# A change to a kernel

A Trainium2 kernel in raw Bass. Each change is traced through the code before it is run; then its result is given, and at the end why.

## The inputs

From the reference program:

~~~python
kernel_name = 'mk_gnn_resnorm_d4_gnn_r8_561e7b'
~~~

The reference program's inputs, by name, type and shape:

~~~text
x: float32 [12500, 16]
src: int32 [412500]
dst: int32 [412500]
edge_attr_16: float32 [412500, 16]
edge_type_8: int32 [412500]
L0_gnn_edge_emb: float32 [8, 256]
L0_gnn_w_ih: float32 [48, 16]
L0_gnn_w_hh: float32 [48, 16]
L0_gnn_b_ih: float32 [48]
L0_gnn_b_hh: float32 [48]
L1_gnn_We: float32 [16, 256]
L1_gnn_be: float32 [256]
L1_gnn_bias: float32 [16]
L2_gnn_W1: float32 [8, 16, 16]
L2_gnn_root1: float32 [16, 16]
L2_gnn_b1: float32 [16]
L2_gnn_W2: float32 [8, 16, 16]
L2_gnn_root2: float32 [16, 16]
L2_gnn_b2: float32 [16]
L3_gnn_W1: float32 [64, 32]
L3_gnn_b1: float32 [64]
L3_gnn_W2: float32 [16, 64]
L3_gnn_b2: float32 [16]
~~~

## The kernel

This version passes the check below. Parts that the changes do not touch are left out, as marked.

~~~python
from contextlib import ExitStack, contextmanager
import concourse.bass as bass
import concourse.mybir as mybir
import numpy as np
F32, I32, BF16 = mybir.dt.float32, mybir.dt.int32, mybir.dt.bfloat16
F16, F8 = mybir.dt.float16, mybir.dt.float8e4
ALU = mybir.AluOpType
ACT = mybir.ActivationFunctionType
AX = mybir.AxisListType
P = 128
N_NODES = 12500
N_EDGES = 412500
D = 16
TYPES = 8
BLOCKS = -(-N_NODES // P)
# ... lines 16 to 19 left out
LOAD_GROUPS = -(-REAL_TILES // P)
# ... lines 21 to 24 left out
Q = 4
QUADS = -(-BLOCKS // Q)
C = 5
# ... lines 28 to 34 left out
NT = GROUPS + 1
BATCH = 10
BATCHES = NT // BATCH
# ... lines 38 to 42 left out
ST_SEL = HOTS * P
ST_KIND = ST_SEL + NT * P
ST_CODE = ST_KIND + NT * 8
# ... lines 46 to 52 stand in the diff
XW = D + ONES
AW = D + 1
X3W = 20
HID = 64
EPS = 1e-5
EVEN = "the count is even, and the loop goes by twos"
# ... lines 59 to 63 left out
    sb = lambda name, shape, dt=F32: ctx.enter_context(nc.sbuf_tensor(name, shape, dt))
    m.src_lo = sb("src_lo", [P, TILES], BF16)
    m.src_hi = sb("src_hi", [P, TILES], BF16)
    m.x = sb("x", [P, BLOCKS, XW])
    m.own48 = sb("own48", [P, BLOCKS + 2, 3, D], BF16)
    m.deg = sb("deg", [P, BLOCKS])
# ... lines 70 to 76 left out
    m.iota = sb("iota", [P, P])
    m.iota_b = sb("iota_b", [P, P], BF16)
# ... lines 79 to 84 left out
    m.zeros = sb("zeros", [P, 384])
    m.steps = sb("steps", [1, BLOCKS + 3], I32)
    m.last = sb("last", [1, BLOCKS], I32)
# ... lines 88 to 107 left out
    sb = lambda name, shape, dt=F32: ctx.enter_context(nc.sbuf_tensor(name, shape, dt))
# ... lines 109 to 123 left out
            def _(sp):
                for s in used:
                    sp.sem_clear(s)
def load_and_constants(nc, m, e, a, tables, rec, spills):
    with ExitStack() as ctx:
        sb = lambda name, shape, dt=F32: ctx.enter_context(nc.sbuf_tensor(name, shape, dt))
        pb = lambda name, shape: ctx.enter_context(nc.psum_tensor(name, shape, F32))
# ... lines 131 to 162 left out
        rows_ready, cols_in_psum, cols_taken, w0_in_psum, ends_ready, ends_in_psum, span_ready, span_in_psum = (
            sem(n) for n in ("rows_ready", "cols_in_psum", "cols_taken", "w0_in_psum", "ends_ready", "ends_in_psum",
                             "span_ready", "span_in_psum"))
        dve_step = sem("dve_step0")
        n_w = [0]
        with nc.Block() as block:
            @block.sync
            def _(sp):
                ids = (a["src"], a["dst"], a["edge_type_8"])
                full = (LOAD_GROUPS - 1) * P * P
# ... lines 173 to 239 left out
            def _(act):
                act.wait_ge(zeros_made, 5)
                for out, in_ in small_loads():
                    act.dma_start(out, in_).then_inc(w_in, 16)
                def group(j):
                    act.wait_ge(cols_in_psum, j + 1)
                    field = lambda n: e.fields[:, bass.ds(j * P, P), n:n + 1].squeeze(2)
                    nc.scalar.copy(src_i[:, bass.ds(j * P, P)], ps_t[0][:, :])
                    nc.scalar.copy(field(3), ps_t[0][:, :])
                    nc.scalar.copy(field(1), ps_t[1][:, :])
                    nc.scalar.activation(field(2), ps_t[2][:, :], ACT.Copy, bias=1.0).then_inc(cols_taken, 1)
                with act.Fori(0, LOAD_GROUPS) as j:
                    group(j)
                act.wait_ge(w_in, 16 * n_w[0])
# ... lines 254 to 411 left out
def sort_pass(nc, m, e, attr, rec, stream, tail):
    with ExitStack() as ctx:
        sb = lambda n, shape, dt=F32: ctx.enter_context(nc.sbuf_tensor(f"sort_{n}", shape, dt))
        pb = lambda n, shape: ctx.enter_context(nc.psum_tensor(f"sort_{n}", shape, F32))
# ... lines 416 to 425 left out
        before = sb("before", [P, Q, C, NT])
# ... lines 427 to 437 left out
        made = sb("made", [P, 2, ST_BYTES // 2], BF16)
        spill_f = sb("spill_f", [1, Q])
# ... lines 440 to 445 stand in the diff
        ps_total = ps_count[:, :, :, HALF * C * NT:HALF * C * NT + HALF * NT].rearrange("p a w (q g) -> p a w q g", q=HALF)
        ps_late_all = pb("ps_late", [P, 512])
# ... lines 448 to 461 stand in the diff
        READY = 4 + 2 * C + Q
        ROW_GROUPS = NT // 4
# ... lines 464 to 484 left out
        with nc.Block() as block:
# ... lines 486 to 575 left out
            def _(act):
# ... lines 577 to 583 left out
                def prepare(n):
# ... lines 585 to 590 left out
                    with act.Fori(i0, i1) as i:
                        for q in range(Q):
                            now = tiles(t0[q] + local(i, i0) * C, C)
# ... lines 594 to 629 left out
            def _(pe):
                mm = nc.tensor.matmul
                def count(a):
                    now = bass.ds(a & 1, 1)
                    pe.wait_ge(hot_made, a + 1)
                    pe.wait_ge(taken, a + 1)
                    for w in range(2):
# ... lines 637 to 639 left out
                        for c in range(C):
                            for later in range(c + 1, C):
                                mm(ps_before[:, now, w, :, later, :].squeeze(1), m.ones_b[:, :], one(c), start=False, stop=True,
                                   skip_group_check=True)
                            last = mm(ps_total[:, now, w, :, :].squeeze(1), m.ones_b[:, :], one(c), start=False, stop=c == C - 1,
                                      skip_group_check=True)
# ... lines 646 to 660 left out
                def turn(b, h):
                    pe.wait_ge(codes_made, b + 1)
                    for n in range(GROUPS_ALL):
                        pe.wait_ge(rows_taken, b * GROUPS_ALL + n + 1)
                        if n == 2 * ROW_GROUPS:
                            pe.wait_ge(sel_t_made, b + 1)
                        if n >= 2 * ROW_GROUPS:
                            pe.sem_inc(pe_passed, 1)
                        for k in range(4):
                            j = 4 * (n % ROW_GROUPS) + k
                            if n < 2 * ROW_GROUPS:
                                what = 1 - n // ROW_GROUPS
                                last = mm(ps_rows[:, n & 1, k, :], code[:, h, what, j:j + 1].to_broadcast([P, P]),
                                          m.ident_h[:, :], start=True, stop=True)
                            else:
# ... lines 676 to 688 stand in the diff
                v.memset(hot_all[:, :, :, :], 0.0)
                v.memset(late_wide[:, :], 0.0)
                v.memset(ring[:, :, :, :, :], 1.0).then_inc(ring_made, 1)
# ... lines 692 to 704 left out
                dve.sem_inc(taken, 2)
                dve.sem_inc(rows_taken, 2)
                dve.sem_inc(built, 2)
                def find(i, n):
                    a = i + n
                    now = bass.ds(a & 1, 1)
                    dve.wait_ge(counted, a + 1)
                    dve.wait_ge(keys_ready, a + 1)
                    shape = [P, 2, HALF * C, NT]
                    v.tensor_tensor(hot_all[:, now, :, 0:HALF * C * NT].squeeze(1).rearrange("p w (k g) -> p w k g", g=NT),
                                    keys[:, place_of(i), :, :].squeeze(1).rearrange("p (w q) c -> p w (q c)", w=2)
                                    .unsqueeze(3).to_broadcast(shape),
                                    row[:, :].unsqueeze(1).unsqueeze(1).to_broadcast(shape), ALU.is_equal).then_inc(hot_made, 1)
                def place(i, n):
                    a = i + n
                    now = bass.ds(a & 1, 1)
# ... lines 721 to 736 left out
                    v.tensor_tensor(base[:, :, :].rearrange("p (w q) g -> p w q g", w=2),
                                    base[:, :, :].rearrange("p (w q) g -> p w q g", w=2),
                                    ps_total[:, now, :, :, :].squeeze(1), ALU.add).then_inc(taken, 1)
# ... lines 740 to 768 left out
                    dve.sem_inc(dve_passed, 1)
# ... lines 770 to 773 left out
                def one_quad(n):
# ... lines 775 to 777 left out
                    v.tensor_scalar(row[:, :], m.iota[:, 0:NT], row_first[:, bass.ds(n, 1)], None, ALU.add)\
                        .then_inc(base_made, 1)
                    dve.wait_ge(base_made, n + 1)
                    find(i0, n)
                    with dve.Fori(i0, i1) as i:
# ... lines 783 to 794 stand in the diff
                    v.tensor_tensor(now[:, ST_KIND:ST_CODE].rearrange("p (j t) -> p j t", t=TYPES),
                                    m.iota[:, 1:1 + TYPES].unsqueeze(1).to_broadcast([P, NT, TYPES]),
                                    recb[:, h, :, D + 3:D + 4].to_broadcast([P, NT, TYPES]), ALU.is_equal, saturate=False)
                    dve.wait_ge(rows_taken, b * GROUPS_ALL + ROW_GROUPS + 2)
                    dve.sem_inc(dve_passed, 1)
                    sel_t = now[:, ST_SELT:ST_SELT + NT * P].rearrange("p (j n) -> p j n", n=P)
                    for js in (slice(0, NT - 1), slice(NT - 1, NT)):
                        last = v.tensor_scalar(sel_t[:, js, :], rows_dst[:, js, 0:P], m.node[:, 0:1], None, ALU.is_equal,
                                               saturate=False)
                    last.then_inc(sel_t_made, 1)
                    hot3 = now[:, 0:GROUPS * SPREAD * P].rearrange("p (j k n) -> p j k n", k=SPREAD, n=P)
                    for w in range(3):
                        js = slice(w * THIRD, (w + 1) * THIRD)
                        dve.wait_ge(rows_taken, b * GROUPS_ALL + ROW_GROUPS + ((w + 1) * THIRD + 3) // 4 + 2)
                        dve.sem_inc(dve_passed, 1)
                        for k in range(SPREAD):
                            v.tensor_scalar(hot3[:, js, k, :], rows_code[:, js, :], m.code_of[:, k:k + 1], None, ALU.is_equal,
                                            saturate=False)
                    v.tensor_scalar(now[:, (HOTS - 1) * P:HOTS * P], rows_code[:, SELF, :], m.code_of[:, 0:1], None,
                                    ALU.is_equal, saturate=False).then_inc(codes_used, 1)
# ... lines 815 to 820 stand in the diff
                    for q in range(Q):
                        build(n * Q + q, q & 1)
                i0, i1 = all_steps(dve)
                with dve.Fori(i0, i1) as i:
# ... lines 825 to 841 left out
                v.tensor_tensor(spill_sum[1][:, 1:Q], spill_sum[0][:, 1:Q], spill_sum[0][:, 0:Q - 1], ALU.add).then_inc(base_made, 1)
                dve.wait_ge(base_made, QUADS + 5)
                v.tensor_copy(spill_sum[0][:, 0:2], spill_sum[1][:, 0:2])
# ... lines 845 to 850 stand in the diff
        sb = lambda n, shape, dt=F32: ctx.enter_context(nc.sbuf_tensor(f"{name}_{n}", shape, dt))
        pb = lambda n, shape: ctx.enter_context(nc.psum_tensor(f"{name}_{n}", shape, F32))
# ... lines 853 to 856 left out
        outer = sb("outer", [P, cols])
# ... lines 858 to 865 left out
        src_ready, turned, same_made, outer_made, sums_ready, place_made, out_ready, step, passed = (
            sem(n) for n in ("src_ready", "turned", "same_made", "outer_made", "sums_ready", "place_made", "out_ready",
                             "step", "passed"))
        rec_in, landed, added = (m.dma_sem(f"{name}_{n}") for n in ("rec_in", "landed", "added"))
# ... lines 870 to 873 left out
        with nc.Block() as block:
            @block.sync
            def _(sp):
                n = count(sp)
                for q in range(Q):
                    with sp.Fori(n[q], n[q + 1]) as i:
                        sp.wait_ge(out_ready, i + 1)
                        sp.sem_inc(passed, 1)
                        at = nc.s_assert_within((i - n[q]) * P + SLOTS, 0, TRASH, skip_runtime_bounds_check_because=BOUNDED)
                        sp.dma_start(recs[:, :], rec[q][bass.ds(at, P), :]).then_inc(rec_in, 16)
            @block.gpsimd
            def _(pool):
                n = total(pool)
                with pool.Fori(0, n) as i:
                    pool.wait_ge(src_ready, i + 1)
                    pool.sem_inc(passed, 1)
                    nc.gpsimd.indirect_dma_start(
                        out=xg[:, :], out_offset=None, in_=table,
                        in_offset=bass.IndirectOffsetOnAxis(ap=src[:, 0:1], axis=0)).then_inc(landed, 16)
                    pool.wait_ge(out_ready, i + 2)
                    pool.wait_ge(added, i * 16)
                    pool.sem_inc(passed, 1)
                    nc.gpsimd.indirect_dma_start(
                        out=sums, out_offset=bass.IndirectOffsetOnAxis(ap=out_idx[:, 0:1], axis=0),
                        in_=out_rows[:, :], in_offset=None, compute_op=ALU.add).then_inc(added, 16)
                pool.wait_ge(added, n * 16)
            @block.tensor
            def _(pe):
                n = total(pe)
                with pe.Fori(0, n) as i:
                    pe.wait_ge(rec_in, i * 16 + 16)
                    nc.tensor.transpose(rows_d[:, :], recs[:, D + 2:D + 3].to_broadcast([P, P]), m.ident[:, :])\
                        .then_inc(turned, 1)
                    pe.wait_ge(same_made, i + 1)
                    pe.wait_ge(outer_made, i + 1)
                    nc.tensor.matmul(summed[:, :], same[:, :], outer[:, :], start=True, stop=True).then_inc(sums_ready, 1)
            @block.scalar
            def _(act):
                n = total(act)
                with act.Fori(0, n) as i:
                    act.wait_ge(sums_ready, i + 1)
                    act.wait_ge(added, i * 16)
                    act.wait_ge(place_made, i + 1)
                    nc.scalar.copy(out_idx[:, :], place[:, :])
                    nc.scalar.copy(out_rows[:, :], summed[:, :]).then_inc(out_ready, 1)
            @block.vector
            def _(dve):
# ... lines 921 to 924 left out
                with dve.Fori(0, n) as i:
                    dve.wait_ge(rec_in, i * 16 + 16)
                    v.tensor_copy(src[:, :], recs[:, D + 4:D + 5]).then_inc(src_ready, 1)
                    if not by_attr:
                        v.tensor_scalar(outer[:, cols - TYPES:cols], m.iota[:, 1:1 + TYPES], recs[:, D + 3:D + 4], None,
                                        ALU.is_equal).then_inc(step, 1)
# ... lines 931 to 944 left out
                    kinds = recs[:, 0:AW] if by_attr else outer[:, cols - TYPES:cols]
                    v.tensor_tensor(outer[:, 0:wide * D].rearrange("p (w f) -> p w f", f=D),
                                    kinds.unsqueeze(2).to_broadcast([P, wide, D]),
                                    xg[:, :].unsqueeze(1).to_broadcast([P, wide, D]), ALU.mult).then_inc(outer_made, 1)
def kind_pass(nc, m, name, stream, spilled, layer, by_count=None, count=False, weights=(), width=D):
# ... lines 950 to 957 stand in the diff
        sem = ctx.enter_context(stage_semaphores(nc, name))
        chunks_in = [BATCH * SPREAD] * (BATCHES - 1) + [HOTS - (BATCHES - 1) * BATCH * SPREAD]
        hot = [sb(f"hot{q}", [P, chunks_in[q] * P // 2], BF16) for q in range(BATCHES)]
        sel = [sb(f"sel{q}", [P, BATCH * P // 2], BF16) for q in range(BATCHES)]
        kind = [sb(f"kind{q}", [P, BATCH * TYPES // 2], BF16) for q in range(BATCHES)]
        extra = [sb(f"extra{h}", [P, sums_w + TYPES]) for h in range(2)]
        feats = [sb(f"feats{n}", [P, BATCH, 3, D], BF16) for n in range(2)]
        masks = [sb(f"masks{n}", [P, BATCH, TYPES, D], BF16) for n in range(2)]
        full = [sb(f"full{n}", [P, BATCH, cols_all], BF16) for n in range(2)]
# ... lines 967 to 988 stand in the diff
        with nc.Block() as block:
            @block.sync
            def _(sp):
                def load_hot(b, q):
                    at, n = q * BATCH * SPREAD * P // 2, chunks_in[q] * P // 2
                    sp.dma_start(hot[q][:, :], stream[bass.ds(b, 1), :, at:at + n].squeeze(0)).then_inc(hot_in[q], 16)
                def load_sel(b, q):
                    at, n = (ST_SEL + q * BATCH * P) // 2, BATCH * P // 2
# ... lines 997 to 1002 left out
                def next_block(b, b2, h):
                    for q in range(BATCHES):
                        sp.wait_ge(gathered, b * BATCHES + q + 1)
                        sp.sem_inc(passed, 1)
                        load_hot(b2, q)
                        sp.wait_ge(expanded, b * BATCHES + q + 3)
                        sp.sem_inc(passed, 1)
                        load_kind(b2, q)
                        sp.wait_ge(added, b * BATCHES + q + 3)
                        sp.sem_inc(passed, 1)
                        load_sel(b2, q)
                        if q == 0 and h is not None:
                            sp.wait_ge(finished, b + 2)
                            sp.sem_inc(passed, 1)
# ... lines 1017 to 1022 left out
                with nc.Fori(0, BLOCKS - 2, 2, engines=[sp.engine], hint_back_edge=True) as pair:
                    b = nc.s_assert_within(pair, 0, BLOCKS - 4, skip_runtime_bounds_check_because=EVEN)
# ... lines 1025 to 1027 left out
                last = BLOCKS - 1
                for q in range(2):
                    sp.wait_ge(gathered, last * BATCHES + q + 1)
# ... lines 1031 to 1052 stand in the diff
                def gather(b, q, h):
                    now = hots(hot[q])
                    pe.wait_ge(taken, b * BATCHES + q + 1)
                    if q == BATCHES - 1:
                        pe.wait_ge(rows_ready, b + 1)
                    pe.wait_ge(hot_in[q], b * 16 + 16)
                    pe.sem_inc(pe_passed, 1)
                    for n in range(BATCH):
                        j = q * BATCH + n
# ... lines 1062 to 1067 left out
                    last.then_inc(gathered, 1)
                def scatter(b, q, h):
                    now = hots(sel[q])
                    pe.wait_ge(expanded, b * BATCHES + q + 3)
                    pe.wait_ge(sel_in[q], b * 16 + 16)
                    if q == 0:
                        pe.wait_ge(finished, b + 1)
                    pe.sem_inc(pe_passed, 1)
                    for n in range(BATCH):
                        j = q * BATCH + n
                        last = mm(acc[h][:, 0:cols_all], now[:, n * P:(n + 1) * P],
                                  full[q & 1][:, n, :], start=j == 0, stop=j == NT - 1)
                    last.then_inc(added, 1)
                def turn(b):
                    pe.wait_ge(own_made, b + 1)
                    for n, (c, w) in enumerate(chunks):
                        last = nc.tensor.transpose(acc_t[0:w, n, :], own[:, c:c + w], m.ident[:, :])
                    last.then_inc(own_turned, 1)
                def multiply(b):
                    pe.wait_ge(turned_out, b + 1)
# ... lines 1088 to 1103 stand in the diff
                    b = nc.s_assert_within(pair, 0, BLOCKS - 2, skip_runtime_bounds_check_because=EVEN)
                    for h in range(2):
                        gather(b + h, 2, h)
                        scatter(b + h, 0, h)
                        turn(b + h)
                        gather(b + h, 3, h)
                        scatter(b + h, 1, h)
# ... lines 1111 to 1123 stand in the diff
                    kinds = hots(kind[q]).rearrange("p (j t) -> p j t", t=TYPES)
                    act.wait_ge(expanded, b * BATCHES + q + 1)
                    act.wait_ge(kind_in[q], b * 16 + 16)
                    act.sem_inc(act_passed, 1)
                    nc.scalar.copy(masks[q & 1][:, :, :, :], kinds.unsqueeze(3).to_broadcast([P, BATCH, TYPES, D]))
                    act.wait_ge(gathered, b * BATCHES + q + 1)
                    nc.scalar.copy(feats[q & 1][:, :, :, :].rearrange("p j k f -> p (j k f)"), got[q & 1][:, 0:BATCH * 3 * D])\
                        .then_inc(taken, 1)
                def turned(b):
                    act.wait_ge(own_turned, b + 1)
                    for n, (c, w) in enumerate(chunks):
                        last = nc.scalar.copy(own_t[0:w, n, :], acc_t[0:w, n, :])
                    last.then_inc(turned_out, 1)
                def keep(b):
                    act.wait_ge(multiplied, b + 1)
                    nc.scalar.copy(m.r_all[:, bass.ds(b, 1), 0:width].squeeze(1), res[:, :])
                nc.scalar.copy(own_rows[:, 0, :, :], m.own48[:, 0, :, :]).then_inc(rows_ready, 1)
                act.sem_inc(expanded, 2)
                take(0, 0, 0)
                with nc.Fori(0, BLOCKS, 2, engines=[act.engine], hint_back_edge=True) as pair:
                    b = nc.s_assert_within(pair, 0, BLOCKS - 2, skip_runtime_bounds_check_because=EVEN)
                    for h in range(2):
                        take(b + h, 1, h)
                        nc.scalar.copy(own_rows[:, 1 - h, :, :], m.own48[:, bass.ds(b + (h + 1), 1), :, :].squeeze(1))\
                            .then_inc(rows_ready, 1)
# ... lines 1149 to 1154 left out
                keep(BLOCKS)
            @block.vector
            def _(dve):
# ... lines 1158 to 1174 stand in the diff
                    by_kind = sums.rearrange("p (t f) -> p t f", f=D)
                    dve.wait_ge(own_turned, b + 1)
                    v.tensor_copy(own[:, sums_w:sums_w + XW], m.x[:, at, :].squeeze(1))
                    dve.wait_ge(added, b * BATCHES + BATCHES + 2)
                    v.tensor_reduce(by_kind, acc[h][:, 0:cols].rearrange("p (t k f) -> p t f k", k=3, f=D), AX.X, ALU.add)\
# ... lines 1180 to 1186 left out
                    if by_count is not None:
                        v.tensor_tensor(by_kind, by_kind, by_count[:, at, :].squeeze(1).unsqueeze(2).to_broadcast([P, TYPES, D]),
                                        ALU.mult).then_inc(own_made, 1)
                    else:
                        dve.sem_inc(own_made, 1)
                    dve.sem_inc(finished, 1)
                dve.sem_inc(finished, 2)
                v.memset(own[:, :], 0.0).then_inc(own_made, 1)
                dve.wait_ge(own_made, 1)
                expand(0, 0, 0)
                with nc.Fori(0, BLOCKS, 2, engines=[dve.engine], hint_back_edge=True) as pair:
                    b = nc.s_assert_within(pair, 0, BLOCKS - 2, skip_runtime_bounds_check_because=EVEN)
                    for h in range(2):
                        for q in range(1, BATCHES):
# ... lines 1201 to 1212 stand in the diff
        sem = ctx.enter_context(stage_semaphores(nc, name))
        st = [sb(f"st{h}", [P, ST_SEL // 2], BF16) for h in range(2)]
        recb = [sb(f"recb{h}", [P, NT, RW]) for h in range(2)]
        extra = [sb(f"extra{h}", [P, cols]) for h in range(2)]
        dst_lo = [sb(f"dst_lo{h}", [P, NT]) for h in range(2)]
        feats = [sb(f"feats{n}", [P, BATCH, D]) for n in range(2)]
        sel = [sb(f"sel{n}", [P, BATCH, P]) for n in range(2)]
        outer = [sb(f"outer{n}", [P, BATCH, cols]) for n in range(2)]
# ... lines 1221 to 1225 left out
        src_hi, src_lo = sb("src_hi", [P, 2, share]), sb("src_lo", [P, 2, share])
# ... lines 1227 to 1230 left out
        hist = pb("hist", [P, 512])[:, 0:BLOCKS]
        st_in = [m.dma_sem(f"{name}_st_in{h}") for h in range(2)]
        extra_in = [m.dma_sem(f"{name}_extra_in{h}") for h in range(2)]
        (gathered, taken, expanded, added, finished, own_made, own_turned, turned_out, multiplied, lo_made, passed,
         rows_ready, pe_passed, hist_made, hist_summed, src_taken, pool_passed, away_made) = (
            sem(n) for n in ("gathered", "taken", "expanded", "added", "finished", "own_made", "own_turned", "turned_out",
# ... lines 1237 to 1241 left out
        with nc.Block() as block:
            @block.sync
            def _(sp):
# ... lines 1245 to 1254 left out
                with nc.Fori(0, QUADS - 1, engines=[sp.engine], hint_back_edge=True) as n:
                    b = n * Q
                    for k in range(Q):
                        sp.wait_ge(added, (b + k) * BATCHES + BATCHES + 2)
# ... lines 1259 to 1266 left out
            def _(pool):
                g = nc.gpsimd
                with nc.Fori(0, BLOCKS, 2, engines=[pool.engine], hint_back_edge=True) as pair:
                    b = nc.s_assert_within(pair, 0, BLOCKS - 2, skip_runtime_bounds_check_because=EVEN)
                    for h in range(2):
                        now = bass.ds((b + h) * share + first_tile, share)
                        pool.wait_ge(hist_made, b + h + 1)
                        g.tensor_copy(src_hi[:, h, :], m.src_hi[:, now]).then_inc(src_taken, 1)
                        g.tensor_copy(src_lo[:, h, :], m.src_lo[:, now]).then_inc(src_taken, 1)
            @block.tensor
            def _(pe):
                mm = nc.tensor.matmul
                def histogram(b, h):
                    pe.wait_ge(hist_made, b + 3)
                    for n in range(share):
                        last = mm(hist[:, :], ends1[h][:, n, BLOCKS:], ends1[h][:, n, 0:BLOCKS], start=False, stop=False,
                                  skip_group_check=True)
                    last.then_inc(hist_summed, 1)
                def gather(b, q, h):
                    now = hots(h)
# ... lines 1287 to 1340 left out
                mm(hist[:, :], m.zeros[:, 0:P], m.zeros[:, 0:BLOCKS], start=False, stop=True,
                   skip_group_check=True).then_inc(multiplied, 1)
# ... lines 1343 to 1374 left out
            def _(dve):
# ... lines 1376 to 1379 left out
                def expand(b, q, h):
                    js = slice(q * BATCH, (q + 1) * BATCH)
                    shape = [P, BATCH, AW, D]
# ... lines 1383 to 1422 left out
        step = sem("step")
        with nc.Block() as block:
            @block.vector
            def _(dve):
                v = nc.vector
                x = m.x[:, :, 0:D]
                if first:
                    v.memset(m.x3[:, :, :], 0.0)
                    v.memset(m.own48[:, BLOCKS:BLOCKS + 2, :, :], 0.0)
                v.tensor_copy(m.own48[:, 0:BLOCKS, 0, :], x).then_inc(step, 1)
                dve.wait_ge(step, 1)
                v.tensor_tensor(rest[:, :, :], x, m.own48[:, 0:BLOCKS, 0, :], ALU.subtract).then_inc(step, 1)
                v.tensor_tensor(m.own48[:, 0:BLOCKS, 1, :], x, m.own48[:, 0:BLOCKS, 0, :], ALU.subtract).then_inc(step, 1)
                dve.wait_ge(step, 3)
                v.tensor_tensor(m.own48[:, 0:BLOCKS, 2, :], rest[:, :, :], m.own48[:, 0:BLOCKS, 1, :], ALU.subtract).then_inc(step, 1)
                dve.wait_ge(step, 4)
def node_pass(nc, m, name, body, table_out=None):
    with ExitStack() as ctx:
        sb = lambda n, shape, dt=F32: ctx.enter_context(nc.sbuf_tensor(f"{name}_{n}", shape, dt))
# ... lines 1442 to 1444 left out
        step, to_act, from_act, x_ready = (sem(n) for n in ("step", "to_act", "from_act", "x_ready"))
# ... lines 1446 to 1474 left out
            def _(act):
                for n, (func, out, in_) in enumerate(asked):
                    act.wait_ge(to_act, n + 1)
                    nc.scalar.activation(out, in_, func).then_inc(from_act, 1)
            @block.sync
            def _(sp):
                if table_out is not None:
                    sp.wait_ge(x_ready, 1)
                    sp.dma_start(table_out.rearrange("(b p) f -> p b f", p=P), m.x[:, :, 0:D]).then_inc(x_out, 16)
                    sp.wait_ge(x_out, 16)
# ... lines 1485 to 1488 left out
        def _(dve):
            nc.vector.tensor_copy(m.x3[:, :, 0:D], m.x[:, :, 0:D])
            nc.vector.tensor_scalar(keep[:, :, :], m.r[:, :, 0:D], 0.0, None, ALU.max).then_inc(h_ready, 1)
            dve.wait_ge(h_ready, 1)
            nc.vector.tensor_copy(m.x[:, :, 0:D], keep[:, :, :]).then_inc(h_ready, 1)
        @block.sync
        def _(sp):
            sp.wait_ge(h_ready, 2)
            sp.dma_start(table_out.rearrange("(b p) f -> p b f", p=P), m.x[:, :, 0:D]).then_inc(h_out, 16)
            sp.wait_ge(h_out, 16)
# ... lines 1499 to 1501 left out
        step, to_act, from_act = (sem(n) for n in ("step", "to_act", "from_act"))
# ... lines 1503 to 1506 left out
            def _(dve):
                v = nc.vector
                v.tensor_reduce(t[:, :], m.cnt[:, :, :], AX.X, ALU.add).then_inc(step, 1)
                dve.wait_ge(step, 1)
                v.tensor_tensor(t[:, :], t[:, :], m.deg[:, :], ALU.add).then_inc(step, 1)
                dve.wait_ge(step, 2)
                v.tensor_scalar(t[:, :], t[:, :], 1e-5, None, ALU.max).then_inc(to_act, 1)
                dve.wait_ge(from_act, 1)
                v.reciprocal(m.deg[:, :], m.deg[:, :]).then_inc(step, 1)
                dve.wait_ge(step, 3)
                v.tensor_copy(m.x3[:, :, D:D + 1].squeeze(2), m.deg[:, :])
                v.tensor_copy(m.x3[:, :, 0:D], m.x[:, :, 0:D]).then_inc(step, 1)
            @block.scalar
            def _(act):
                act.wait_ge(to_act, 1)
                nc.scalar.activation(m.deg[:, :], t[:, :], ACT.Sqrt).then_inc(from_act, 1)
            @block.sync
            def _(sp):
                sp.wait_ge(step, 4)
                sp.dma_start(table3.rearrange("(b p) f -> p b f", p=P), m.x3[:, :, :]).then_inc(out_done, 16)
                sp.wait_ge(out_done, 16)
def spill_sheaf_pass(nc, m, rec, table, sums):
    with ExitStack() as ctx:
        sb = lambda n, shape, dt=F32: ctx.enter_context(nc.sbuf_tensor(f"x4_{n}", shape, dt))
        pb = lambda n, shape: ctx.enter_context(nc.psum_tensor(f"x4_{n}", shape, F32))
# ... lines 1532 to 1559 left out
        ones_made, ids_ready, idx_ready, turned, x_ready, hid_in_psum, hid_ready, v_ready, same_made, msg_made, sums_ready, \
            place_made, out_ready, step, passed = (
                sem(n) for n in ("ones_made", "ids_ready", "idx_ready", "turned", "x_ready", "hid_in_psum", "hid_ready", "v_ready",
                                 "same_made", "msg_made", "sums_ready", "place_made", "out_ready", "step", "passed"))
        rec_in, landed, added = (m.dma_sem(f"x4_{n}") for n in ("rec_in", "landed", "added"))
# ... lines 1565 to 1567 left out
        with nc.Block() as block:
            @block.sync
            def _(sp):
                n = [0] + [sp.value_load(m.spill[0:1, k:k + 1], min_val=1, max_val=TILES * Q) for k in range(1, Q + 1)]
                for k in range(Q):
                    with nc.Fori(n[k], n[k + 1], engines=[sp.engine], hint_back_edge=True) as i:
                        sp.wait_ge(out_ready, i + 1)
                        sp.sem_inc(passed, 1)
                        at = nc.s_assert_within((i - n[k]) * P + SLOTS, 0, TRASH, skip_runtime_bounds_check_because=BOUNDED)
                        sp.dma_start(recs[:, :], rec[k][bass.ds(at, P), :]).then_inc(rec_in, 16)
            @block.gpsimd
            def _(pool):
                n = total(pool)
                with nc.Fori(0, n, engines=[pool.engine], hint_back_edge=True) as i:
                    pool.wait_ge(idx_ready, i + 1)
                    pool.sem_inc(passed, 1)
                    for k in range(2):
                        nc.gpsimd.indirect_dma_start(
                            out=xg[:, k, :], out_offset=None, in_=table,
                            in_offset=bass.IndirectOffsetOnAxis(ap=idx[:, k:k + 1], axis=0)).then_inc(landed, 16)
                    pool.wait_ge(out_ready, i + 2)
                    pool.wait_ge(added, i * 32)
                    pool.sem_inc(passed, 1)
                    for k in range(2):
                        nc.gpsimd.indirect_dma_start(
                            out=sums[k], out_offset=bass.IndirectOffsetOnAxis(ap=out_idx[:, k:k + 1], axis=0),
                            in_=out_rows[:, k, :], in_offset=None, compute_op=ALU.add).then_inc(added, 16)
                pool.wait_ge(added, n * 32)
            @block.tensor
            def _(pe):
                mm, tr = nc.tensor.matmul, nc.tensor.transpose
# ... lines 1599 to 1618 left out
            def _(act):
                n = total(act)
                act.wait_ge(ones_made, 1)
                with nc.Fori(0, n, engines=[act.engine], hint_back_edge=True) as i:
                    act.wait_ge(turned, i + 1)
                    nc.scalar.copy(x_t[0:D, :, :], ps_x[0:D, 0:2, :]).then_inc(x_ready, 1)
                    act.wait_ge(hid_in_psum, i + 1)
                    nc.scalar.activation(hid[:, :], ps_h, ACT.Relu).then_inc(hid_ready, 1)
                    act.wait_ge(sums_ready, i + 1)
                    act.wait_ge(added, i * 32)
                    act.wait_ge(place_made, i + 1)
                    nc.scalar.copy(out_idx[:, :], place[:, :])
                    nc.scalar.copy(out_rows[:, :, :], summed).then_inc(out_ready, 1)
# ... lines 1632 to 1682 left out
def slot_sheaf_pass(nc, m, stream, tail):
# ... lines 1684 to 1687 left out
    NS = NT // SUB
    SET = (0, 1, 2, 0, 1)
    with ExitStack() as ctx:
        sb = lambda n, shape, dt=F32: ctx.enter_context(nc.sbuf_tensor(f"sheaf_{n}", shape, dt))
        pb = lambda n, shape: ctx.enter_context(nc.psum_tensor(f"sheaf_{n}", shape, F32))
# ... lines 1693 to 1748 left out
        with nc.Block() as block:
# ... lines 1750 to 1863 left out
            def _(pe):
                mm = nc.tensor.matmul
                def turn(s_all, s):
                    q, first = s >> 1, (s & 1) * SUB
                    now, own_side = hots(gather[q]), side[s // (NS // 2)]
# ... lines 1869 to 2093 left out
            def _(sp):
                for k in range(2):
                    sp.dma_start(part[k][:, :, :], sums[k][0:NODE_PAD, :].rearrange("(b p) f -> p b f", p=P))\
                        .then_inc(part_in, 16)
                sp.wait_ge(part_in, 32)
# ... lines 2099 to 2110 left out
            def _(sp):
                whole = (BLOCKS - 1) * P
                sp.dma_start(out[0:whole, :].rearrange("(b p) f -> p b f", p=P), m.x[:, 0:BLOCKS - 1, 0:D])\
                    .then_inc(y_done, 16)
                sp.dma_start(out[whole:N_NODES, :], m.x[0:LAST_NODES, BLOCKS - 1, 0:D]).then_inc(y_done, 16)
                sp.wait_ge(y_done, 32)
# ... lines 2117 to 2119 left out
        feats = m.x[:, :, 0:D]
# ... lines 2121 to 2134 left out
        y, feats = tmp[0][:, :, :], m.x[:, :, 0:D]
# ... lines 2136 to 2210 left out
~~~

## The check

Each version is built for the chip and then run in the instruction-level simulator with its race detector on. The run must end, and the outputs must be finite and agree with the reference within bounds. A version can fail by a data race, a semaphore race, a deadlock, NaN or inf, wrong values, a read of memory that it has not written, or a refusal by the build. The simulator fills memory that was never written with NaN and refuses most reads of bytes that still belong to an earlier tile.

## Change 1, to the kernel above

~~~diff
--- before.py
+++ after.py
@@ -46,7 +46,8 @@
 ST_SELT = ST_CODE + NT * 4
 ST_BYTES = ST_SELT + NT * P
 NOWHERE = 1000000.0
-SHARES = (5, 18, 5, 5)
+ATTR_SHARE = 18
+SORT_SHARE = 15
 LOCAL = 4095
 T_BIG = 4096.0
 ONES = 2
@@ -440,6 +441,12 @@
         spill_i = sb("spill_i", [1, Q], I32)
         spill_sum = [sb(f"spill_sum{k}", [1, Q]) for k in range(2)]
         zero_rec = sb("zero_rec", [P, RW])
+        ends_room = m.own48.rearrange("p b k f -> p (b k f)").bitcast(F8)
+        sources = sb("sources", [P, 2, 2, SORT_SHARE], BF16)
+        lo1 = [ends_room[:, h * SORT_SHARE * P:(h + 1) * SORT_SHARE * P].rearrange("p (t n) -> p t n", n=P) for h in range(2)]
+        hi_at = 2 * SORT_SHARE * P
+        hi1 = [ends_room[:, hi_at + h * SORT_SHARE * BLOCKS:hi_at + (h + 1) * SORT_SHARE * BLOCKS]
+               .rearrange("p (t n) -> p t n", n=BLOCKS) for h in range(2)]
         HALF = Q // 2
         ps_count = pb("ps_count", [P, 2, 2, 512])
         ps_before = ps_count[:, :, :, 0:HALF * C * NT].rearrange("p a w (q c g) -> p a w q c g", q=HALF, c=C)
@@ -448,14 +455,16 @@
         ps_late = ps_late_all[:, 0:Q * C].rearrange("p (q c) -> p q c", q=Q)
         ps_late_total = ps_late_all[:, Q * C:Q * C + Q]
         ps_rows = pb("ps_rows", [P, 2, 4, P])
+        ps_hist = pb("ps_hist", [P, 512])
+        hist, numbers = ps_hist[:, 0:BLOCKS], ps_hist[:, P:2 * P]
         (keys_ready, fields_ready, idx_ready, scattered, hot_made, counted, taken, late_made, late_counted, step,
          rows_ready, rows_taken, codes_made, built, passed, sp_passed, base_made, ring_made, spill_made,
-         dve_passed, pe_passed, act_passed, sel_t_made, codes_used) = (
+         dve_passed, pe_passed, act_passed, sel_t_made, codes_used, numbers_made, sources_taken, ends_made, ends_summed, hist_done) = (
             sem(n) for n in (
                 "keys_ready", "fields_ready", "idx_ready", "scattered", "hot_made", "counted", "taken", "late_made",
                 "late_counted", "step", "rows_ready", "rows_taken", "codes_made", "built", "passed", "sp_passed",
                 "base_made", "ring_made", "spill_made", "dve_passed", "pe_passed",
-                "act_passed", "sel_t_made", "codes_used"))
+                "act_passed", "sel_t_made", "codes_used", "numbers_made", "sources_taken", "ends_made", "ends_summed", "hist_done"))
         landed = [m.dma_sem(f"sort_landed{k}") for k in range(2)]
         attr_in, rec_in, stored, wiped = (m.dma_sem(f"sort_{n}") for n in ("attr_in", "rec_in", "stored", "wiped"))
         LINKS = 14
@@ -676,13 +685,25 @@
                                 last = mm(ps_rows[:, n & 1, k, :], hots(h)[:, ST_SELT + j * P:ST_SELT + (j + 1) * P],
                                           m.ident_b[:, :], start=True, stop=True)
                         last.then_inc(rows_ready, 1)
+                def count_sources(b, h):
+                    pe.wait_ge(ends_made, b + 1)
+                    pe.sem_inc(pe_passed, 1)
+                    for n in range(SORT_SHARE):
+                        last = mm(hist, lo1[h][:, n, :], hi1[h][:, n, :], start=False, stop=False, skip_group_check=True)
+                    last.then_inc(ends_summed, 1)
+                mm(hist, m.zeros[:, 0:P], m.zeros[:, 0:BLOCKS], start=True, stop=False, skip_group_check=True)
+                pe.sem_inc(ends_summed, 2)
                 one_quad(0)
                 with pe.Fori(0, QUADS - 1) as n:
                     one_quad(n + 1)
                     for q in range(Q):
                         turn(n * Q + q, q & 1)
+                        count_sources(n * Q + q, q & 1)
                 for b in range((QUADS - 1) * Q, BLOCKS):
                     turn(b, b & 1)
+                    count_sources(b, b & 1)
+                mm(hist, m.zeros[:, 0:P], m.zeros[:, 0:BLOCKS], start=False, stop=True, skip_group_check=True)\
+                    .then_inc(hist_done, 1)
             @block.vector
             def _(dve):
                 v = nc.vector
@@ -783,12 +804,25 @@
                         find(i + 1, n)
                         place(i, n)
                     dve.sem_inc(taken, 1)
+                def split_sources(b, h):
+                    dve.wait_ge(sources_taken, b + 1)
+                    dve.wait_ge(ends_summed, b + 1)
+                    dve.sem_inc(dve_passed, 1)
+                    for k, (out, w) in enumerate(((hi1, BLOCKS), (lo1, P))):
+                        shape = [P, SORT_SHARE, w]
+                        last = v.tensor_tensor(out[h], sources[:, h, k, :].unsqueeze(2).to_broadcast(shape),
+                                               numbers[:, 0:w].unsqueeze(1).to_broadcast(shape), ALU.is_equal, saturate=False)
+                    last.then_inc(ends_made, 1)
                 def build(b, h):
                     now = hots(h)
+                    mine = bass.ds(b * SORT_SHARE + ATTR_SHARE * BLOCKS, SORT_SHARE)
+                    v.tensor_copy(sources[:, h, 0, :], m.src_hi[:, mine])
+                    v.tensor_copy(sources[:, h, 1, :], m.src_lo[:, mine]).then_inc(sources_taken, 1)
                     dve.wait_ge(rec_in, b * 16 + 16)
                     v.tensor_copy(code[:, h, 0, :], recb[:, h, :, D + 1:D + 2].squeeze(2))
                     v.tensor_scalar(code[:, h, 1, :], recb[:, h, :, D + 2:D + 3].squeeze(2), m.minus_first[:, bass.ds(b, 1)],
                                     None, ALU.add).then_inc(codes_made, 1)
+                    split_sources(b, h)
                     dve.wait_ge(stored, b * 32 + 32)
                     dve.sem_inc(dve_passed, 1)
                     v.tensor_copy(made[:, h, ST_CODE // 2:ST_SELT // 2].bitcast(F32), recb[:, h, :, D + 1:D + 2].squeeze(2))
@@ -815,6 +849,8 @@
                     dve.wait_ge(sel_t_made, b + 1)
                     dve.wait_ge(codes_used, b + 1)
                     dve.sem_inc(built, 1)
+                v.tensor_copy(numbers, m.iota[:, :]).then_inc(numbers_made, 1)
+                dve.wait_ge(numbers_made, 1)
                 one_quad(0)
                 with dve.Fori(0, QUADS - 1) as n:
                     one_quad(n + 1)
@@ -845,6 +881,8 @@
                 v.tensor_tensor(spill_sum[0][:, 2:Q], spill_sum[1][:, 2:Q], spill_sum[1][:, 0:Q - 2], ALU.add).then_inc(base_made, 1)
                 dve.wait_ge(base_made, QUADS + 6)
                 v.tensor_copy(m.spill[:, 1:Q + 1], spill_sum[0][:, :])
+                dve.wait_ge(hist_done, 1)
+                v.tensor_tensor(m.deg[:, :], m.deg[:, :], hist, ALU.add)
 def spill_pass(nc, m, name, rec, table, sums, wide, by_attr):
     cols = wide * D + (0 if by_attr else TYPES)
     with ExitStack() as ctx:
@@ -950,8 +988,6 @@
     cols = TYPES * 3 * D
     cols_all = cols + (TYPES if count else 0)
     sums_w = TYPES * D
-    share = SHARES[layer]
-    first_tile = sum(SHARES[:layer]) * BLOCKS
     with ExitStack() as ctx:
         sb = lambda n, shape, dt=F32: ctx.enter_context(nc.sbuf_tensor(f"{name}_{n}", shape, dt))
         pb = lambda n, shape: ctx.enter_context(nc.psum_tensor(f"{name}_{n}", shape, F32))
@@ -967,22 +1003,18 @@
         own = sb("own", [P, sums_w + XW])
         own_t = sb("own_t", [P, 2, P])
         own_rows = sb("own_rows", [P, 2, 3, D], BF16)
-        hi1 = [sb(f"hi1{h}", [P, share, BLOCKS], BF16) for h in range(2)]
-        lo1 = [sb(f"lo1{h}", [P, share, P], BF16) for h in range(2)]
-        src_hi, src_lo = sb("src_hi", [P, 2, share]), sb("src_lo", [P, 2, share])
         acc = [pb(f"acc{h}", [P, 512]) for h in range(2)]
         got = [pb(f"got{n}", [P, 512]) for n in range(2)]
         acc_t = pb("acc_t", [P, 4, P])
         res = pb("res", [P, 512])[:, 0:width]
-        hist = pb("hist", [P, 512])[:, 0:BLOCKS]
         hot_in = [m.dma_sem(f"{name}_hot_in{q}") for q in range(BATCHES)]
         sel_in = [m.dma_sem(f"{name}_sel_in{q}") for q in range(BATCHES)]
         kind_in = [m.dma_sem(f"{name}_kind_in{q}") for q in range(BATCHES)]
         extra_in = [m.dma_sem(f"{name}_extra_in{h}") for h in range(2)]
-        (gathered, taken, expanded, added, finished, own_made, own_turned, turned_out, multiplied, hist_made, hist_summed,
-         step, passed, src_taken, rows_ready, pe_passed, dve_passed, act_passed) = (
+        (gathered, taken, expanded, added, finished, own_made, own_turned, turned_out, multiplied,
+         step, passed, rows_ready, pe_passed, dve_passed, act_passed) = (
             sem(n) for n in ("gathered", "taken", "expanded", "added", "finished", "own_made", "own_turned", "turned_out",
-                             "multiplied", "hist_made", "hist_summed", "step", "passed", "src_taken", "rows_ready", "pe_passed", "dve_passed", "act_passed"))
+                             "multiplied", "step", "passed", "rows_ready", "pe_passed", "dve_passed", "act_passed"))
         chunks = ((0, sums_w), (sums_w, XW))
         def hots(tile):
             return tile[:, :].bitcast(F8)
@@ -1031,22 +1063,6 @@
                     load_hot(0, q)
                 sp.wait_ge(expanded, last * BATCHES + 3)
                 load_kind(0, 0)
-            @block.gpsimd
-            def _(pool):
-                g = nc.gpsimd
-                with nc.Fori(0, BLOCKS, 2, engines=[pool.engine], hint_back_edge=True) as pair:
-                    b = nc.s_assert_within(pair, 0, BLOCKS - 2, skip_runtime_bounds_check_because=EVEN)
-                    for h in range(2):
-                        now = bass.ds((b + h) * share + first_tile, share)
-                        pool.wait_ge(hist_summed, b + h + 1)
-                        g.tensor_copy(src_hi[:, h, :], m.src_hi[:, now]).then_inc(src_taken, 1)
-                        g.tensor_copy(src_lo[:, h, :], m.src_lo[:, now]).then_inc(src_taken, 1)
-                        pool.wait_ge(src_taken, (b + h) * 2 + 2)
-                        pool.sem_inc(passed, 1)
-                        for n in range(share):
-                            g.tensor_scalar(hi1[h][:, n, :], m.iota_b[:, 0:BLOCKS], src_hi[:, h, n:n + 1], None, ALU.is_equal)
-                            last = g.tensor_scalar(lo1[h][:, n, :], m.iota_b[:, :], src_lo[:, h, n:n + 1], None, ALU.is_equal)
-                        last.then_inc(hist_made, 1)
             @block.tensor
             def _(pe):
                 mm = nc.tensor.matmul
@@ -1088,16 +1104,8 @@
                     for n, (c, w) in enumerate(chunks):
                         last = mm(res[:, :], own_t[0:w, n, :], weights[n], start=n == 0, stop=n == len(chunks) - 1)
                     last.then_inc(multiplied, 1)
-                def histogram(b, h):
-                    pe.wait_ge(hist_made, b + 1)
-                    for n in range(share):
-                        last = mm(hist[:, :], lo1[h][:, n, :], hi1[h][:, n, :], start=False, stop=False,
-                                  skip_group_check=True)
-                    last.then_inc(hist_summed, 1)
-                pe.sem_inc(hist_summed, 2)
                 pe.sem_inc(added, 2)
                 pe.sem_inc(taken, 2)
-                mm(hist[:, :], m.zeros[:, 0:P], m.zeros[:, 0:BLOCKS], start=True, stop=False, skip_group_check=True)
                 gather(0, 0, 0)
                 gather(0, 1, 0)
                 with nc.Fori(0, BLOCKS, 2, engines=[pe.engine], hint_back_edge=True) as pair:
@@ -1111,13 +1119,10 @@
                         gather(b + h + 1, 0, 1 - h)
                         multiply(b + h)
                         scatter(b + h, 2, h)
-                        histogram(b + h, h)
                         gather(b + h + 1, 1, 1 - h)
                         scatter(b + h, 3, h)
                 turn(BLOCKS)
                 multiply(BLOCKS)
-                mm(hist[:, :], m.zeros[:, 0:P], m.zeros[:, 0:BLOCKS], start=False, stop=True,
-                   skip_group_check=True).then_inc(multiplied, 1)
             @block.scalar
             def _(act):
                 def take(b, q, h):
@@ -1158,17 +1163,15 @@
                 v = nc.vector
                 def expand(b, q, h):
                     kinds = hots(kind[q]).rearrange("p (j t) -> p j t", t=TYPES)
-                    shape = [P, BATCH, TYPES, D]
+                    shape = [P, BATCH, TYPES, 3, D]
                     dve.wait_ge(taken, b * BATCHES + q + 3)
                     dve.wait_ge(added, b * BATCHES + q + 1)
                     dve.sem_inc(dve_passed, 1)
                     if count:
                         v.tensor_copy(full[q & 1][:, :, cols:cols_all], kinds)
-                    for k in range(3):
-                        last = v.tensor_tensor(full[q & 1][:, :, 0:cols].rearrange("p j (t k f) -> p j t k f", t=TYPES, k=3)[:, :, :, k, :],
-                                               feats[q & 1][:, :, k:k + 1, :].to_broadcast(shape),
-                                               masks[q & 1][:, :, :, :], ALU.mult)
-                    last.then_inc(expanded, 1)
+                    v.tensor_tensor(full[q & 1][:, :, 0:cols].rearrange("p j (t k f) -> p j t k f", t=TYPES, k=3),
+                                    feats[q & 1][:, :, :, :].unsqueeze(2).to_broadcast(shape),
+                                    masks[q & 1][:, :, :, :].unsqueeze(3).to_broadcast(shape), ALU.mult).then_inc(expanded, 1)
                 def finish(b, h, b2):
                     at = bass.ds(b, 1)
                     sums = own[:, 0:sums_w]
@@ -1201,12 +1204,10 @@
                             expand(b + h, q, h)
                         expand(b + h + 1, 0, 1 - h)
                         finish(b + h, h, b)
-                dve.wait_ge(multiplied, BLOCKS + 2)
-                v.tensor_tensor(m.deg[:, :], m.deg[:, :], hist[:, :], ALU.add)
 def attr_pass(nc, m, name, stream, rec, spilled, weights):
     cols = AW * D
-    share = SHARES[1]
-    first_tile = SHARES[0] * BLOCKS
+    share = ATTR_SHARE
+    first_tile = 0
     with ExitStack() as ctx:
         sb = lambda n, shape, dt=F32: ctx.enter_context(nc.sbuf_tensor(f"{name}_{n}", shape, dt))
         pb = lambda n, shape: ctx.enter_context(nc.psum_tensor(f"{name}_{n}", shape, F32))
~~~

### Trace

1. Hunks in order.
- Constants: `SHARES` gives way to `ATTR_SHARE = 18`, `SORT_SHARE = 15`.
- `sort_pass` buffers: `ends_room` is an F8 view of `m.own48`; `lo1`, `hi1` are slices of it; `sources` is new SBUF.
- `sort_pass` PSUM and semaphores: `ps_hist` split into `hist` (columns 0:98) and `numbers` (128:256); five new semaphores.
- PE: `count_sources`, opening and closing zero matmuls on `hist`.
- DVE: `split_sources`, copies into `sources` in `build`.
- DVE: `numbers` filled from `m.iota`.
- DVE tail: `m.deg += hist` after `hist_done`.
- `kind_pass`: `share`, `hi1`, `lo1`, `src_hi`, `src_lo`, `hist`, three semaphores, the gpsimd block and the PE histogram go.
- `expand`: three `tensor_tensor` merged into one of shape `[P, BATCH, TYPES, 3, D]`.
- `kind_pass` tail removed; `attr_pass` starts at tile 0.

2. Tile cover. BLOCKS = ceil(12500/128) = 98. Old shares sum to 33, and 18 + 15 = 33. `attr_pass` takes tiles 0..1763. `mine` starts at 1764 for b = 0, 2499 for b = 49, and 3219 for b = 97, ending at 3233. The top of 33·98 = 3234 equals the old top. `build` runs for b = 0..95 in the loop (QUADS = 25); the DVE tail for 96 and 97 lies in lines left out.

3. Size of `ends_room`. `own48` holds 100·3·16·2 = 9600 bytes per partition. `lo1` takes 0..3839, `hi_at` = 3840, `hi1[0]` takes 3840..5309 and `hi1[1]` 5310..6779. All fit. These bytes are written by `split_sources` before `count_sources` reads them. The split pass rewrites all three parts of rows `0:BLOCKS` and, `if first`, rows 98 and 99 (bytes 9408 up, untouched). The call order of the passes is in lines left out.

4. PSUM banks in `sort_pass`. `ps_count` is 2048 fp32, 4 banks; `ps_late` 1; `ps_rows` 1024 fp32, 2 banks; `ps_hist` 1. The sum is 8, the number of banks per partition, so it fits exactly on the printed allocations.

5. Semaphores of the new chain. PE presets `ends_summed` to 2. `split_sources(b)` waits `ends_summed >= b + 1`. For b = 0 and 1 the preset passes. For b = 2 it needs 3, the end of `count_sources(0)`, the last reader of `lo1[0]`/`hi1[0]`. For b = 97 it needs 98, the end of `count_sources(95)`. `count_sources(b)` waits `ends_made >= b + 1`. The SBUF double buffer is thus guarded both ways. `sources[:, h]` is rewritten in `build(b + 2)`. Before that, `built` was raised after waits on `sel_t_made` and `codes_used` from later DVE instructions of `build(b)`.

6. Can the chain deadlock? `turn(b)` needs `codes_made >= b + 1`, raised before `split_sources(b)`. `split_sources(b)` needs only `count_sources(b - 2)`, which PE issues before `turn(b - 1)`. `count_sources(b)` needs only `split_sources(b)`. No cycle forms.

7. Do `hist` and `numbers` collide? Both sit in the one 2 KiB bank of `ps_hist`, on all 128 partitions. The Trainium skill, PSUM — Partial Sum Buffer, states that two engines on one bank and quadrant at once collide even on disjoint columns, and that guarding must go by bank, not address.
- At the start, PE issues `mm(hist, m.zeros..., start=True)` with no printed wait. DVE issues `v.tensor_copy(numbers, m.iota[:, :])` after its memsets. `numbers_made` is waited on by DVE alone. The preset `pe.sem_inc(ends_summed, 2)` is a sequencer increment, not a completion signal, and DVE meets it only later. Nothing orders these two writes.
- In the loop, `split_sources(1)` reads `numbers` once `ends_summed >= 2`, which the preset already gives. `count_sources(0)` writes `hist` after `turn(0)`. The question is whether `build(0)` holds DVE until then. Its waits are on `rows_taken`, `sel_t_made` and `codes_used`, which reach at most the matmuls of `turn(0)`; `count_sources(0)` is issued after them. So `count_sources(b - 1)` writes the bank while `split_sources(b)` may read it, for b = 1, 49 and 97 alike.
This is an unordered bank conflict, a fault that shows at run time.

8. Operands of `split_sources`. One tensor input comes from PSUM (`numbers`), the other from SBUF, which respects the one-PSUM-input limit. The output is F8 in SBUF with `saturate=False`, and values 0 and 1 are exact. The patterns have two free dimensions, `[15, w]`. The fp32 write of `numbers` is a 4-byte dtype. The matmuls take `[128,128]` and `[128,98]` F8 operands with 98 output columns, under 512. The `start=True` matmul clears bits bank-wide but not data, so `numbers` survives, and later `start=False` matmuls add on columns 0:98.

9. The merged `expand`. The free shape is `[10, 8, 3, 16]`, four dimensions.
- Output: steps j = `cols_all`, t = 48, k = 16, f = 1; t, k, f are contiguous and could fold.
- `feats`: steps j = 48, t = 0, k = 16, f = 1; k and f fold to 48, leaving three.
- `masks`: steps j = 128, t = 16, k = 0, f = 1; j and t fold to 80 steps of 16, leaving three.
The Trainium skill, DVE: scalar operands, raw-bit mode, write accounting and state across instructions, names the tensor-tensor layout as three 3-D patterns. As written, each operand has four free dimensions. The passing `find` uses `[P, 2, HALF * C, NT]` and merges `(q c)` by hand to stay at three; the old `expand` looped over k, also three. Each operand would fit only if the builder folds dimensions per operand, and the Trainium skill does not say that it does. The arithmetic itself matches the old loop: `full[j,t,k,f] = feats[j,k,f]·masks[j,t,f]`.

10. Removed waits in `kind_pass`. `dve.wait_ge(multiplied, BLOCKS + 2)` guarded only the `hist` read. `keep(BLOCKS)` still waits `multiplied >= 99`; `multiply` runs 98 times in the loop plus once, giving 99. The gpsimd block took `src_taken`, `hist_made`, `hist_summed` and its `passed` increments with it, and SP still increments `passed` without a printed waiter.

11. The moved add. `m.deg += hist` waits `hist_done >= 1`, raised by the closing matmul; matmuls finish in program order. The first writer of `m.deg` lies in lines left out.

12. Weighing. Two faults stand. The merged `tensor_tensor` is written with four free dimensions against a 3-D layout; a refusal there comes at build, on every schedule, before any run. It is not certain, since every operand can fold to three. If the build accepts it, the shared bank of `hist` and `numbers` in step 7 has no ordering line and should be met as a data race. The forecast is a refusal by the build, with the bank conflict next.

Verdict before the run: the build refuses it (chance of passing: 17 in 100).

### Result

The version failed with a data race.

~~~text
PsumBankConflict: PSUM bank conflict (core 0): DVE WRITE(sort_ps_hist) and the earlier PE WRITE(sort_ps_hist) both use PSUM bank 7, partitions 0-31, and nothing orders them: the earlier instruction is PE instruction #85 and engine DVE is only synchronized with PE instructions through #84.
Prior Instruction I-3099 :  PE Matmult out=[dt.float32@sort_ps_hist_set:[[512, 128], [1, 98]]] in=[dt.float32@zeros_set:[[384, 128], [1, 98]], dt.float32@zeros_set:[[384, 128], [1, 128]]] start_tensor_calc=True stop_tensor_calc=False tile_size=(128, 128) tile_position=(0, 0) 
Current Instruction I-5254 : DVE TensorCopy out=[dt.float32@sort_ps_hist_set+128:[[512, 128], [1, 128]]] in=[dt.float32@iota_set:[[128, 128], [1, 128]]]  update:S[sort_numbers_made]++1
~~~

## Trying a fix

Step 7 found this: I-3099 is PE's opening `hist` matmul, #85, and I-5254 is DVE's copy into `numbers`; DVE knows PE only through #84. Its loop reads conflict too. All eight banks are taken, so `split_sources` should read the table already in SBUF, `m.iota`.

~~~diff
--- before.py
+++ after.py
@@ -457,13 +457,13 @@
         ps_rows = pb("ps_rows", [P, 2, 4, P])
         ps_hist = pb("ps_hist", [P, 512])
-        hist, numbers = ps_hist[:, 0:BLOCKS], ps_hist[:, P:2 * P]
+        hist = ps_hist[:, 0:BLOCKS]
         (keys_ready, fields_ready, idx_ready, scattered, hot_made, counted, taken, late_made, late_counted, step,
          rows_ready, rows_taken, codes_made, built, passed, sp_passed, base_made, ring_made, spill_made,
-         dve_passed, pe_passed, act_passed, sel_t_made, codes_used, numbers_made, sources_taken, ends_made, ends_summed, hist_done) = (
+         dve_passed, pe_passed, act_passed, sel_t_made, codes_used, sources_taken, ends_made, ends_summed, hist_done) = (
             sem(n) for n in (
                 "keys_ready", "fields_ready", "idx_ready", "scattered", "hot_made", "counted", "taken", "late_made",
                 "late_counted", "step", "rows_ready", "rows_taken", "codes_made", "built", "passed", "sp_passed",
                 "base_made", "ring_made", "spill_made", "dve_passed", "pe_passed",
-                "act_passed", "sel_t_made", "codes_used", "numbers_made", "sources_taken", "ends_made", "ends_summed", "hist_done"))
+                "act_passed", "sel_t_made", "codes_used", "sources_taken", "ends_made", "ends_summed", "hist_done"))
         landed = [m.dma_sem(f"sort_landed{k}") for k in range(2)]
         attr_in, rec_in, stored, wiped = (m.dma_sem(f"sort_{n}") for n in ("attr_in", "rec_in", "stored", "wiped"))
@@ -812,5 +812,5 @@
                         shape = [P, SORT_SHARE, w]
                         last = v.tensor_tensor(out[h], sources[:, h, k, :].unsqueeze(2).to_broadcast(shape),
-                                               numbers[:, 0:w].unsqueeze(1).to_broadcast(shape), ALU.is_equal, saturate=False)
+                                               m.iota[:, 0:w].unsqueeze(1).to_broadcast(shape), ALU.is_equal, saturate=False)
                     last.then_inc(ends_made, 1)
                 def build(b, h):
@@ -850,6 +850,4 @@
                     dve.wait_ge(codes_used, b + 1)
                     dve.sem_inc(built, 1)
-                v.tensor_copy(numbers, m.iota[:, :]).then_inc(numbers_made, 1)
-                dve.wait_ge(numbers_made, 1)
                 one_quad(0)
                 with dve.Fori(0, QUADS - 1) as n:
~~~

With `numbers` gone, DVE touches `ps_hist` only in the tail, after `hist_done`, so both the opening conflict and the loop reads vanish. The comparison sees the same values, and no SBUF or PSUM is added. The build already accepted the merged `expand`. What remains is what the early stop hid: the order of `m.own48` being filled and overlaid, and the left-out tail blocks 96 and 97. A pass is likely. Chance of passing: 83 in 100.

The patched version passed the check.

The patched version passed, so reading `m.iota` cures the fault and adds no order. The new chain and the single `expand` stay. Given up is the PSUM source of the comparison: `split_sources` now has two SBUF inputs. "Its loop reads conflict too" was not reported by a run and rests partly on left-out lines that raise `rec_in` and `stored`. The version was not run on a chip.

## Why change 1 failed

The deciding rule comes from the Trainium skill, PSUM — Partial Sum Buffer: two engines may not use one bank and quadrant at once, even on disjoint columns. The kernel before the change also opened `hist` with an unguarded zero matmul, but there `hist` had its own bank, which DVE read only after `dve.wait_ge(multiplied, BLOCKS + 2)`.

On a chip, overlapping accesses raise `PSUM_COLLISION`, and the same page says a colliding VectorE write is mostly dropped.

The trace in hindsight. Step 7 found the exact pair ("Nothing orders these two writes"), but step 12 ranked it second: "The forecast is a refusal by the build". That rested on step 9, which left open whether the builder folds dimensions per operand, although it had itself shown that `feats` and `masks` fold to three and that the output could fold. The failing version was built and ran, and the patched version passed with `expand` unchanged, so this second fault was not one. The pair in step 7 needed no assumption about the builder and should have ranked first. Step 7's list of the waits in `build(0)` leaves out `rec_in` and `stored`, whose raisers are in lines left out, so the read overlap in its second bullet is less firm than the pair of writes. The counts of 33 tiles per block, 6780 bytes and 8 banks hold on recount.

To carry over. When a change carves two views out of one PSUM tile, list every engine that touches that bank and find the waits that order each pair of accesses by different engines to the same 32-partition quadrant of it, since disjoint columns give no protection. An unordered pair proven from printed lines outranks a build refusal that depends on unknown builder behaviour.
